# A change to a kernel

A Trainium2 kernel in Tile for eight cores. Each change is traced through the code before it is run; then its result is given, and at the end why.

## The inputs

From the reference program:

~~~python
kernel_name = 'mk_sandwich_d1_jaxref_r8_98fb61'
~~~

The reference program's inputs, by name, type and shape, before any split over the cores:

~~~text
L0_attn_x: bfloat16 [1, 2048, 128]
L0_attn_W_hg: bfloat16 [256, 128]
L0_attn_W_out: bfloat16 [128, 128]
L0_ffn_wqkv: bfloat16 [2, 128, 1536]
L0_ffn_q_scale: bfloat16 [2, 64]
L0_ffn_k_scale: bfloat16 [2, 64]
L0_ffn_wo: bfloat16 [2, 512, 128]
L0_ffn_ln_g: bfloat16 [2, 128]
L0_ffn_ln_b: bfloat16 [2, 128]
L0_ffn_w1: bfloat16 [2, 128, 682]
L0_ffn_b1: bfloat16 [2, 682]
L0_ffn_w2: bfloat16 [2, 341, 128]
L0_ffn_b2: bfloat16 [2, 128]
~~~

## The kernel

This version passes the check below. Lines that stand in the diff are not repeated here, as marked.

~~~python
import numpy as np
import ml_dtypes
import concourse.bass as bass
from concourse import mybir
BF = mybir.dt.bfloat16
F32 = mybir.dt.float32
ACT = mybir.ActivationFunctionType
ALU = mybir.AluOpType
GROUPS = [list(range(8))]
T = 384
OFF = 100
Q0 = 64
W = T - Q0
def input_shard_spec():
    return {}
def _tables():
    e = np.arange(32) * 2.0
    inv = 1.0 / 10000.0 ** (e / 64.0)
    t = np.arange(T, dtype=np.float64)
    f = inv[:, None] * t[None, :]
    base = (e + 0.4 * 64) / (1.4 * 64)
    sc = base[:, None] ** ((t - T // 2) / 32.0)[None, :]
    planes = (8.0 * np.cos(f) * sc, 8.0 * np.sin(f) * sc, np.cos(f) / sc, np.sin(f) / sc)
    tab = np.stack([np.concatenate([m] * 4, 0) for m in planes], 1)
    return tab.astype(ml_dtypes.bfloat16)
def _masks():
    kk = np.arange(128)[:, None]
    i = np.arange(64)[None, :]
    band = (kk - 64 <= i) & (kk >= i)
    m = np.zeros((2, 128, 2, 64))
    for r in range(2):
        for w in (1, 2):
            ok = band.copy()
            if r == 0:
                qpos, kpos = 64 * w + i, 64 * (w - 1) + kk
                ok &= (kpos >= OFF) | (qpos < OFF)
            m[r, :, w - 1, :] = np.where(ok, 0.0, -30000.0)
    g = np.where(band, 0.0, -30000.0)
    return m, g
def kernel(tc, ins, outs):
    nc = tc.nc
    out = outs[0]
    x = ins["L0_attn_x"]
    V, S, G, PE, SP = nc.vector, nc.scalar, nc.gpsimd, nc.tensor, nc.sync
    tab_d = nc.inline_tensor(_tables(), name="rope_tab")
    mdyn, mgen = _masks()
    cst = np.zeros((128, 768), np.float32)
    cst[:, 0:128] = np.eye(128)
    cst[:, 128:256] = np.eye(128) - 1.0 / 128
    cst[:, 256:448] = np.concatenate([mgen] * 3, 1)
    for h in range(4):
        cst[32 * h : 32 * h + 32, 448 + h] = 1.0
    cst[:, 452] = 1.0 / 128
    cst[:, 456:520] = 1.0
    for h in range(4):
        cst[h, 520 + 32 * h : 520 + 32 * h + 32] = 1.0
        cst[4 + h, 648 + 32 * h : 648 + 32 * h + 32] = 1.0
    cst_d = nc.inline_tensor(cst.astype(ml_dtypes.bfloat16), name="cst")
    per = np.zeros((2, 128, 130), np.float32)
    per[:, :, 0:128] = mdyn.reshape(2, 128, 128)
    per[1, :, 128] = 1.0
    per_d = nc.inline_tensor(per.astype(ml_dtypes.bfloat16), name="percore")
    idf_d = nc.inline_tensor(np.eye(128, dtype=np.float32), name="idf")
    with (
        tc.sbuf_pool(name="c", bufs=1) as cp,
        tc.sbuf_pool(name="w", bufs=2) as wp,
        tc.psum_pool(name="px", bufs=1) as pxp,
        tc.psum_pool(name="pb", bufs=2) as pbp,
        tc.psum_pool(name="ps", bufs=3) as psp,
    ):
        def ps(shape, dt=F32):
            return psp.tile(shape, dt, name="ps", tag="ps")
        def big():
            return pbp.tile([128, 2, 512], F32, name="big", tag="big")
        pid = SP.partition_id()
        g0 = nc.s_assert_within(pid * 252 + (1948 - 2048 * ((pid + 7) // 8)), 0, 1948, skip_runtime_bounds_check_because="pid is in 0..7")
# ... lines 77 to 167 stand in the diff
                PE.transpose(pt[:, c, :], whg_n[:, c, :], ident)
            V.tensor_copy(out=whg[:], in_=pt[:])
# ... lines 170 to 235 stand in the diff
                S.activation(out=scr[:, n, :], in_=po[:, n, :], func=ACT.Square, accum_out=qb[:, n : n + 1])
# ... lines 237 to 294 stand in the diff
                        n = 128 if c < 2 else 85
                        o = 341 * g + 128 * c
                        PE.matmul(pb[0:n, 3 * g + c : 3 * g + c + 1], lhsT=w1[:, l, o : o + n], rhs=lbb[:, l : l + 1], start=True, stop=True)
# ... lines 298 to 351 stand in the diff
                    pv = ps([128, 512])
                    PE.matmul(pv[:], lhsT=hs[:, 128 * n : 128 * n + 128], rhs=wqkv[:, l, 1024:1536], start=True, stop=True)
                    S.copy(out=va[:, n, :], in_=pv[:])
                pT = wp.tile([128, 8, W], BF, name="pT")
                oT = wp.tile([128, 4, W], BF, name="oT")
                def sims(c):
                    g, j = c // 2, c % 2
                    px = big()
                    for i in range(2):
                        PE.matmul(px[:, i, 0:W], lhsT=ident, rhs=msk[:].rearrange("p w q -> p (w q)"), start=True, stop=False, skip_group_check=True)
                    for w in range(1, 6):
                        for a in range(2):
                            for i in range(2):
# ... lines 365 to 372 stand in the diff
                    for w in range(1, 6):
                        for i in range(2):
# ... lines 375 to 405 stand in the diff
                    V.tensor_copy(out=XA[:], in_=X[:, Q0:T])
                pc_ = ps([128, T])
                PE.matmul(pc_[:, Q0:T], lhsT=cmat, rhs=h2[:, Q0:T], start=True, stop=True)
                S.activation(out=sq2[:, Q0:T], in_=pc_[:, Q0:T], func=ACT.Square)
                pv = ps([128, 3])
                for n in range(3):
                    PE.matmul(pv[:, n : n + 1], lhsT=sq2[:, 128 * n : 128 * n + 128], rhs=invn, start=True, stop=True)
                r2 = wp.tile([128, 3], BF, name="r2")
                ln_exp(r2[:], pv[:], 3, bias=eps[:])
                S.preload_act_table_set("gelu_and_others")
                pb = ps([128, T])
                for n in range(3):
                    a = Q0 if n == 0 else 0
                    PE.matmul(pb[:, 128 * n + a : 128 * n + 128], lhsT=r2[:, n : n + 1].to_broadcast([128, 128]), rhs=ident[:, a:128], start=True, stop=True, skip_group_check=True)
# ... lines 420 to 426 stand in the diff
                    PE.matmul(pa[0:n, 1, 0:W], lhsT=w1c[:, l, 128 * c : 128 * c + n], rhs=hn[:], start=True, stop=True)
# ... lines 428 to 473 stand in the diff
~~~

## The check

Each version is built for the chip and then run in the instruction-level simulator with its race detector on. The run must end, and the outputs must be finite and agree with the reference within bounds. A version can fail by a data race, a semaphore race, a deadlock, NaN or inf, wrong values, a read of memory that it has not written, or a refusal by the build. The simulator fills memory that was never written with NaN and refuses most reads of bytes that still belong to an earlier tile. Tile gives a tile its slot at its first write; tiles of one tag take their slots in the order in which the code first writes them, while other ready work may be reordered; a deadlock over slots is found when the kernel is built.

## Change 1, to the kernel above

~~~diff
--- before.py
+++ after.py
@@ -77,91 +77,102 @@
         g1 = nc.s_assert_within(pid * 252, 0, 1764, skip_runtime_bounds_check_because="pid is in 0..7")
         first = nc.s_assert_within((pid + 7) // 8, 0, 1, skip_runtime_bounds_check_because="pid is in 0..7")
         xt = cp.tile([128, 3, 128], BF, name="xt")
+        SP.dma_start(out=xt[:, 1:3, :], in_=x[0, bass.ds(g1 + 28, 256), :].rearrange("(n p) d -> p n d", p=128))
         SP.dma_start(out=xt[0:OFF, 0, :], in_=x[0, bass.ds(g0, OFF), :])
         SP.dma_start(out=xt[OFF:128, 0, :], in_=x[0, bass.ds(g1, 28), :])
-        SP.dma_start(out=xt[:, 1:3, :], in_=x[0, bass.ds(g1 + 28, 256), :].rearrange("(n p) d -> p n d", p=128))
-        msk = cp.tile([128, 5, 64], BF, name="msk")
         pc = cp.tile([128, 130], BF, name="pc")
         SP.dma_start(out=pc[:], in_=per_d[bass.ds(first, 1), :, :].rearrange("o p c -> p (o c)"))
         nz = pc[:, 128:129]
+        xr = cp.tile([128, 2, 128], BF, name="xr")
+        SP.dma_start(out=xr[:], in_=x[0, bass.ds(g1 + 28, 256), :].rearrange("(p n) d -> p n d", n=2))
+        cs = cp.tile([128, 776], BF, name="cs")
         whg_n = cp.tile([128, 2, 128], BF, name="whg_n")
+        raw = cp.tile([2, 128], BF, name="raw")
+        rows = cp.tile([2, 4 * 128], BF, name="rows")
+        rows2 = cp.tile([2, 2 * 128 + 682], BF, name="rows2")
+        wout_n = cp.tile([128, 128], BF, name="wout_n")
+        tab = cp.tile([128, 4, T], BF, name="tab")
+        wqkv = cp.tile([128, 2, 1536], BF, name="wqkv")
+        wo = cp.tile([128, 2, 4, 128], BF, name="wo")
+        w1 = cp.tile([128, 2, 682], BF, name="w1")
+        w2 = cp.tile([128, 2, 3, 128], BF, name="w2")
+        b2r = cp.tile([1, 2, 128], BF, name="b2r")
+        idf = cp.tile([128, 128], F32, name="idf")
+        S.dma_start(out=cs[:, 0:768], in_=cst_d[:, :])
         S.dma_start(out=whg_n[:], in_=ins["L0_attn_W_hg"].rearrange("(c p) d -> p c d", p=128))
-        cs = cp.tile([128, 776], BF, name="cs")
-        S.dma_start(out=cs[:, 0:768], in_=cst_d[:, :])
+        S.dma_start(out=raw[:, 0:64], in_=ins["L0_ffn_q_scale"][:, :])
+        S.dma_start(out=raw[:, 64:128], in_=ins["L0_ffn_k_scale"][:, :])
+        S.dma_start(out=tab[:, 2:4, :], in_=tab_d[:, 2:4, :])
+        G.dma_start(out=rows2[:, 0:128], in_=ins["L0_ffn_ln_g"][:, :])
+        G.dma_start(out=rows2[:, 128:256], in_=ins["L0_ffn_ln_b"][:, :])
+        G.dma_start(out=rows2[:, 256:938], in_=ins["L0_ffn_b1"][:, :])
+        SP.dma_start(out=tab[:, 0:2, :], in_=tab_d[:, 0:2, :])
+        SP.dma_start(out=wqkv[:, 0, :], in_=ins["L0_ffn_wqkv"][0, :, :])
+        SP.dma_start(out=wout_n[:], in_=ins["L0_attn_W_out"][:, :])
+        SP.dma_start(out=w1[:], in_=ins["L0_ffn_w1"].rearrange("l p c -> p l c"))
+        SP.dma_start(out=wqkv[:, 1, :], in_=ins["L0_ffn_wqkv"][1, :, :])
+        for l in range(2):
+            SP.dma_start(out=wo[:, l, :, :], in_=ins["L0_ffn_wo"][l, :, :].rearrange("(c p) d -> p c d", p=128))
+        for l in range(2):
+            SP.dma_start(out=w2[:, l, 0:2, :], in_=ins["L0_ffn_w2"][l, 0:256, :].rearrange("(c p) d -> p c d", p=128))
+        SP.dma_start(out=w2[0:85, :, 2, :], in_=ins["L0_ffn_w2"][:, 256:341, :].rearrange("l p d -> p l d"))
+        SP.dma_start(out=b2r[:], in_=ins["L0_ffn_b2"][:, :].rearrange("(o l) d -> o l d", o=1))
+        SP.dma_start(out=idf[:], in_=idf_d[:, :])
         ident = cs[:, 0:128]
         cmat = cs[:, 128:256]
         sel4 = cs[:, 448:452]
         invn = cs[:, 452:453]
         ones64 = cs[:, 456:520]
         hsq, hsk = cs[0:8, 520:648], cs[0:8, 648:776]
-        S.dma_start(out=cs[:, 768:776], in_=cst_d[:, 760:768])
-        wout_n = cp.tile([128, 128], BF, name="wout_n")
-        S.dma_start(out=wout_n[:], in_=ins["L0_attn_W_out"][:, :])
-        wqkv = cp.tile([128, 2, 1536], BF, name="wqkv")
-        for l in range(2):
-            SP.dma_start(out=wqkv[:, l, :], in_=ins["L0_ffn_wqkv"][l, :, :])
-        tab = cp.tile([128, 4, T], BF, name="tab")
-        SP.dma_start(out=tab[:], in_=tab_d[:, :, :])
-        wo = cp.tile([128, 2, 4, 128], BF, name="wo")
-        for l in range(2):
-            SP.dma_start(out=wo[:, l, :, :], in_=ins["L0_ffn_wo"][l, :, :].rearrange("(c p) d -> p c d", p=128))
-        w1 = cp.tile([128, 2, 682], BF, name="w1")
-        SP.dma_start(out=w1[:], in_=ins["L0_ffn_w1"].rearrange("l p c -> p l c"))
-        w2 = cp.tile([128, 2, 3, 128], BF, name="w2")
-        for l in range(2):
-            SP.dma_start(out=w2[:, l, 0:2, :], in_=ins["L0_ffn_w2"][l, 0:256, :].rearrange("(c p) d -> p c d", p=128))
-        SP.dma_start(out=w2[0:85, :, 2, :], in_=ins["L0_ffn_w2"][:, 256:341, :].rearrange("l p d -> p l d"))
-        b2r = cp.tile([1, 2, 128], BF, name="b2r")
-        SP.dma_start(out=b2r[:], in_=ins["L0_ffn_b2"][:, :].rearrange("(o l) d -> o l d", o=1))
-        idf = cp.tile([128, 128], F32, name="idf")
-        SP.dma_start(out=idf[:], in_=idf_d[:, :])
-        raw = cp.tile([2, 128], BF, name="raw")
-        G.dma_start(out=raw[:, 0:64], in_=ins["L0_ffn_q_scale"][:, :])
-        G.dma_start(out=raw[:, 64:128], in_=ins["L0_ffn_k_scale"][:, :])
-        rows = cp.tile([2, 6 * 128 + 682], BF, name="rows")
-        G.dma_start(out=rows[:, 512:640], in_=ins["L0_ffn_ln_g"][:, :])
-        G.dma_start(out=rows[:, 640:768], in_=ins["L0_ffn_ln_b"][:, :])
-        G.dma_start(out=rows[:, 768:1450], in_=ins["L0_ffn_b1"][:, :])
         eps = cp.tile([128, 1], F32, name="eps")
-        V.memset(eps[:], 1e-5)
         onesr = cp.tile([1, W], BF, name="onesr")
-        V.memset(onesr[:], 1.0)
         hs = cp.tile([128, T], BF, name="hs")
-        V.memset(hs[64:128, 0:1], 0.0)
         h2 = cp.tile([128, T], BF, name="h2")
         sq2 = cp.tile([128, T], BF, name="sq2")
-        V.memset(sq2[:, 0:64], 0.0)
-        sqs = {}
-        for g in range(2):
-            for s in range(2):
-                sqs[g, s] = cp.tile([128, 2, T], BF, name=f"sq{g}{s}")
-                if s == 0:
-                    V.memset(sqs[g, s][:, :, 0:64], 0.0)
+        zer = cp.tile([128, T], BF, name="zer")
+        sts = cp.tile([128, 8], F32, name="sts")
+        nzf = cp.tile([128, 1], F32, name="nzf")
+        msk = cp.tile([128, 5, 64], BF, name="msk")
+        sqs = {(g, s): cp.tile([128, 2, T], BF, name=f"sq{g}{s}") for g in range(2) for s in range(2)}
         qk = {(g, s): cp.tile([128, 2, T], BF, name=f"qk{g}{s}") for g in range(2) for s in range(2)}
         X = pxp.tile([128, T], F32, name="X")
         SET6 = "natural_log_exp_and_others"
-        def rstd(dst, src, scale):
-            t = wp.tile([128, 24], F32, name="lnt")
-            n = src.free_size() if hasattr(src, "free_size") else None
-            return t, n
-        def ln_exp(dst, src, n, scale=1.0, bias=None, p0=0):
+        ENG = mybir.EngineType
+        def tcols(n):
+            return slice(0, 128) if n == 0 else slice(127 + n, T, 2)
+        def ln_exp(dst, src, n, scale=1.0, bias=None):
             t = wp.tile([128, 24], F32, name="lnt")
             if bias is None:
-                S.activation(out=t[p0:, 0:n], in_=src, func=ACT.Ln, scale=scale)
+                S.activation(out=t[:, 0:n], in_=src, func=ACT.Ln, scale=scale)
             else:
-                S.activation(out=t[p0:, 0:n], in_=src, func=ACT.Ln, scale=scale, bias=bias)
-            S.activation(out=dst, in_=t[p0:, 0:n], func=ACT.Exp, scale=-0.5)
+                S.activation(out=t[:, 0:n], in_=src, func=ACT.Ln, scale=scale, bias=bias)
+            S.activation(out=dst, in_=t[:, 0:n], func=ACT.Exp, scale=-0.5)
         def ln_stats(srcs):
             st = wp.tile([128, 3, 6], F32, name="st")
             mv = wp.tile([128, 3, 2], F32, name="mv")
-            for n in range(3):
+            for n in (1, 2, 0):
                 V.bn_stats(out=st[:, n, :], in_=srcs(n))
+            for n in (1, 2, 0):
                 V.bn_aggr(out=mv[:, n, :], in_=st[:, n, :])
             r = wp.tile([128, 3], F32, name="r")
             ln_exp(r[:], mv[:, :, 1], 3, bias=eps[:])
             return mv, r
-        with tc.manual_schedule(engines={mybir.EngineType.Activation}):
+        with tc.manual_schedule(engines={ENG.Activation, ENG.DVE, ENG.PE, ENG.Pool}):
             S.preload_act_table_set(SET6)
+            V.memset(eps[:], 1e-5)
+            V.memset(onesr[:], 1.0)
+            V.memset(hs[64:128, 0:1], 0.0)
+            V.memset(sq2[:, 0:64], 0.0)
+            for g in range(2):
+                V.memset(sqs[g, 0][:, :, 0:64], 0.0)
+            V.memset(sts[:, 0:1], 0.0)
+            V.memset(zer[:], 0.0)
+            vpid = V.partition_id()
+            for s in range(2):
+                G.tensor_copy(
+                    out=rows[:, 256 * s : 256 * s + 256].rearrange("l (a h e) -> l a h e", a=2, h=4),
+                    in_=raw[:, 64 * s : 64 * s + 64].rearrange("l (a e) -> l a e", a=2).unsqueeze(2).to_broadcast([2, 2, 4, 32]),
+                )
             whg = cp.tile([128, 2, 128], BF, name="whg")
             pt = ps([128, 2, 128], BF)
             for c in range(2):
@@ -170,66 +181,84 @@
             mv, r = ln_stats(lambda n: xt[:, n, :])
             S.preload_act_table_set("sigmoid_and_others")
             xn = cp.tile([128, 3, 128], BF, name="xn")
-            for n in range(3):
+            pt = ps([128, T], BF)
+            for n in (1, 2, 0):
                 V.tensor_scalar(out=xn[:, n, :], in0=xt[:, n, :], scalar1=mv[:, n, 0:1], scalar2=r[:, n : n + 1], op0=ALU.subtract, op1=ALU.mult)
-            pt = ps([128, 3, 128], BF)
-            for n in range(3):
-                PE.transpose(pt[:, n, :], xn[:, n, :], ident)
+                PE.transpose(pt[:, 128 * n : 128 * n + 128], xn[:, n, :], ident)
             xnT = cp.tile([128, T], BF, name="xnT")
-            V.tensor_copy(out=xnT[:], in_=pt[:].rearrange("p n t -> p (n t)"))
+            V.tensor_copy(out=xnT[:], in_=pt[:])
             ph = big()
             PE.matmul(ph[:, 0, 0:T], lhsT=whg[:, 0, :], rhs=xnT[:], start=True, stop=True)
             PE.matmul(ph[:, 1, 0:T], lhsT=whg[:, 1, :], rhs=xnT[:], start=True, stop=True)
+            vecf = cp.tile([128, 2, 12], F32, name="vecf")
+            pvec = ps([128, 4, 2], BF)
+            for j in range(4):
+                PE.transpose(pvec[:, j, :], rows[:, 128 * j : 128 * j + 128], ident[0:2, 0:2])
+            V.tensor_copy(out=vecf[:, :, 0:4].rearrange("p l j -> p j l"), in_=pvec[:])
+            TA = cp.tile([128, 2, 2, 2, 2, T], BF, name="TA")
+            def tables(E, l, s):
+                E.tensor_scalar(out=TA[:, l, s, 0, :, :], in0=tab[:, 2 * s : 2 * s + 2, :], scalar1=vecf[:, l, 2 * s : 2 * s + 1], scalar2=None, op0=ALU.mult)
+                E.tensor_scalar(out=TA[:, l, s, 1, 0, :], in0=tab[:, 2 * s + 1, :], scalar1=vecf[:, l, 2 * s + 1 : 2 * s + 2], scalar2=-1.0, op0=ALU.mult, op1=ALU.mult)
+                E.tensor_scalar(out=TA[:, l, s, 1, 1, :], in0=tab[:, 2 * s, :], scalar1=vecf[:, l, 2 * s + 1 : 2 * s + 2], scalar2=None, op0=ALU.mult)
+            wsp = cp.tile([128, 2, 2, 2, 2, 128], BF, name="wsp")
+            def split_w(l):
+                src = wqkv[:, l, 0:1024].rearrange("p (s h a e) -> p s h a e", s=4, h=4, a=2)
+                for a in range(2):
+                    G.tensor_copy(
+                        out=wsp[:, l, :, :, a, :].rearrange("p s g (h e) -> p (s g) h e", h=4),
+                        in_=src[:, :, :, a, :],
+                    )
+            split_w(0)
             sh = cp.tile([128, T], BF, name="sh")
             sg = cp.tile([128, T], BF, name="sg")
             at = cp.tile([128, T], F32, name="at")
-            g1_ = cp.tile([128, T], BF, name="g1_")
-            g2_ = cp.tile([128, T], BF, name="g2_")
+            ga = cp.tile([128, T], BF, name="ga")
+            gb = cp.tile([128, T], BF, name="gb")
             bt = cp.tile([128, T], BF, name="bt")
             H = cp.tile([128, 253], F32, name="H")
             hl = cp.tile([128, T], BF, name="hl")
             junk = cp.tile([128, 252], F32, name="junk")
-            for a, b in ((0, 252), (252, T)):
+            def sig(a, b):
                 S.activation(out=sh[:, a:b], in_=ph[:, 0, a:b], func=ACT.Sigmoid)
+                S.activation(out=sg[:, a:b], in_=ph[:, 1, a:b], func=ACT.Sigmoid)
                 S.activation(out=at[:, a:b], in_=ph[:, 1, a:b], func=ACT.Sigmoid, scale=-1.0)
-                S.activation(out=sg[:, a:b], in_=ph[:, 1, a:b], func=ACT.Sigmoid)
-                V.tensor_scalar(out=g1_[:, a:b], in0=sh[:, a:b], scalar1=0.5, scalar2=None, op0=ALU.min)
-                V.scalar_tensor_tensor(out=g2_[:, a:b], in0=ph[:, 0, a:b], scalar=0.0, in1=g1_[:, a:b], op0=ALU.max, op1=ALU.add)
-                if a == 0:
-                    V.tensor_tensor(out=at[:, OFF : OFF + 1], in0=at[:, OFF : OFF + 1], in1=nz, op=ALU.mult)
-                    V.tensor_scalar(out=junk[:], in0=at[:, 0:252], scalar1=1.0, scalar2=None, op0=ALU.mult, op1=ALU.mult, accum_out=H[:, 252:253])
-                V.tensor_tensor(out=bt[:, a:b], in0=g2_[:, a:b], in1=sg[:, a:b], op=ALU.mult)
-                if a == 0:
-                    V.tensor_tensor_scan(out=H[:, 0:252], data0=at[:, 0:252], data1=bt[:, 0:252], initial=0.0, op0=ALU.mult, op1=ALU.add)
+            def gb_(a, b):
+                V.tensor_scalar(out=ga[:, a:b], in0=sh[:, a:b], scalar1=0.5, scalar2=None, op0=ALU.min)
+                V.scalar_tensor_tensor(out=gb[:, a:b], in0=ph[:, 0, a:b], scalar=0.0, in1=ga[:, a:b], op0=ALU.max, op1=ALU.add)
+                V.tensor_tensor(out=bt[:, a:b], in0=gb[:, a:b], in1=sg[:, a:b], op=ALU.mult)
+            sig(0, 252)
+            gb_(0, 252)
+            V.tensor_tensor(out=at[:, OFF : OFF + 1], in0=at[:, OFF : OFF + 1], in1=nz, op=ALU.mult)
+            V.tensor_tensor_scan(out=H[:, 0:252], data0=at[:, 0:252], data1=bt[:, 0:252], initial=0.0, op0=ALU.mult, op1=ALU.add)
+            V.tensor_scalar(out=junk[:], in0=at[:, 0:252], scalar1=1.0, scalar2=None, op0=ALU.mult, op1=ALU.mult, accum_out=H[:, 252:253])
             every = cp.tile([128, 8, 2], F32, name="every")
             with tc.collective(replica_groups=GROUPS, shared_outs=[every[:]], sems=1) as cc:
                 (recv,) = cc.sems
                 inc = cc.remote_dma_broadcast_einops(every[:], H[:, 251:253], remote_sem=recv, repeat="R p f -> S p R f")
                 cc.wait_inc(recv, inc, acquire=[every[:]])
+            sig(252, T)
             S.preload_act_table_set(SET6)
             S.copy(out=hl[:, 0:252], in_=H[:, 0:252])
-            V.tensor_tensor_scan(out=hl[:, 252:T], data0=at[:, 252:T], data1=bt[:, 252:T], initial=H[:, 251:252], op0=ALU.mult, op1=ALU.add)
-            zer = cp.tile([128, T], BF, name="zer")
-            G.memset(zer[:], 0.0)
-            cpr = cp.tile([128, T], BF, name="cpr")
-            V.tensor_tensor_scan(out=cpr[:], data0=at[:], data1=zer[:], initial=1.0, op0=ALU.mult, op1=ALU.add)
             wout = cp.tile([128, 128], BF, name="wout")
             pt = ps([128, 128])
             PE.matmul(pt[:], lhsT=wout_n[:], rhs=cmat, start=True, stop=True)
             S.copy(out=wout[:], in_=pt[:])
+            gb_(252, T)
+            V.tensor_tensor_scan(out=hl[:, 252:T], data0=at[:, 252:T], data1=bt[:, 252:T], initial=H[:, 251:252], op0=ALU.mult, op1=ALU.add)
+            cpr = cp.tile([128, T], BF, name="cpr")
+            V.tensor_tensor_scan(out=cpr[:], data0=at[:], data1=zer[:], initial=1.0, op0=ALU.mult, op1=ALU.add)
             po = ps([128, 3, 128])
             for n in range(3):
-                PE.matmul(po[:, n, :], lhsT=hl[:, 128 * n : 128 * n + 128], rhs=wout[:], start=(n == 0), stop=False, skip_group_check=True)
-            sts = cp.tile([128, 8], F32, name="sts")
-            V.memset(sts[:, 0:1], 0.0)
+                PE.matmul(po[:, n, :], lhsT=hl[:, tcols(n)], rhs=wout[:], start=(n == 0), stop=False, skip_group_check=True)
             V.tensor_tensor_scan(out=sts[:, 1:8], data0=every[:, 0:7, 1], data1=every[:, 0:7, 0], initial=0.0, op0=ALU.mult, op1=ALU.add)
-            vpid = V.partition_id()
+            woutc = cp.tile([128, 128], BF, name="woutc")
             carry = cp.tile([128, 1], F32, name="carry")
             V.tensor_copy(out=carry[:], in_=sts[:, bass.ds(vpid, 1)])
-            woutc = cp.tile([128, 128], BF, name="woutc")
             V.tensor_scalar(out=woutc[:], in0=wout[:], scalar1=carry[:], scalar2=None, op0=ALU.mult)
             for n in range(3):
-                PE.matmul(po[:, n, :], lhsT=cpr[:, 128 * n : 128 * n + 128], rhs=woutc[:], start=False, stop=(n == 2), skip_group_check=True)
+                PE.matmul(po[:, n, :], lhsT=cpr[:, tcols(n)], rhs=woutc[:], start=False, stop=(n == 2), skip_group_check=True)
+            tables(V, 0, 1)
+            tables(V, 0, 0)
             qb = cp.tile([128, 3], F32, name="qb")
             scr = cp.tile([128, 3, 128], BF, name="scr")
             for n in range(3):
@@ -237,58 +266,39 @@
             rb = cp.tile([128, 3], F32, name="rb")
             ln_exp(rb[:], qb[:], 3, scale=1.0 / 128, bias=eps[:])
             x1 = cp.tile([128, 3, 128], F32, name="x1")
-            for n in range(3):
-                V.scalar_tensor_tensor(out=x1[:, n, :], in0=po[:, n, :], scalar=rb[:, n : n + 1], in1=xt[:, n, :], op0=ALU.mult, op1=ALU.add)
+            for n in (1, 2, 0):
+                V.scalar_tensor_tensor(out=x1[:, n, :], in0=po[:, n, :], scalar=rb[:, n : n + 1], in1=xt[:, 0, :] if n == 0 else xr[:, n - 1, :], op0=ALU.mult, op1=ALU.add)
             mv, r = ln_stats(lambda n: x1[:, n, :])
-            y = cp.tile([128, 3, 128], BF, name="y")
-            for n in range(3):
-                V.tensor_scalar(out=y[:, n, :], in0=x1[:, n, :], scalar1=mv[:, n, 0:1], scalar2=r[:, n : n + 1], op0=ALU.subtract, op1=ALU.mult)
-            for n in range(3):
-                PE.matmul(X[:, 128 * n : 128 * n + 128], lhsT=y[:, n, :], rhs=ident, start=(n == 0), stop=False, skip_group_check=True)
+            V.tensor_copy(out=nzf[:], in_=nz)
             V.tensor_copy(out=msk[:, 0:2, :], in_=pc[:, 0:128].rearrange("p (w q) -> p w q", q=64))
             V.tensor_copy(out=msk[:, 2:5, :], in_=cs[:, 256:448].rearrange("p (w q) -> p w q", q=64))
-            for s in range(2):
-                G.tensor_copy(
-                    out=rows[:, 256 * s : 256 * s + 256].rearrange("l (a h e) -> l a h e", a=2, h=4),
-                    in_=raw[:, 64 * s : 64 * s + 64].rearrange("l (a e) -> l a e", a=2).unsqueeze(2).to_broadcast([2, 2, 4, 32]),
-                )
-            pvec = ps([128, 12, 2], BF)
-            for j in range(6):
-                PE.transpose(pvec[:, j, :], rows[:, 128 * j : 128 * j + 128], ident[0:2, 0:2])
-            for g in range(2):
+            y = cp.tile([128, 3, 128], BF, name="y")
+            for i, n in enumerate((1, 2, 0)):
+                V.tensor_scalar(out=y[:, n, :], in0=x1[:, n, :], scalar1=mv[:, n, 0:1], scalar2=r[:, n : n + 1], op0=ALU.subtract, op1=ALU.mult)
+                PE.matmul(X[:, tcols(n)], lhsT=y[:, n, :], rhs=ident, start=(i == 0), stop=False, skip_group_check=True)
+            split_w(1)
+            for s in (1, 0):
+                tables(G, 1, s)
+            w1c = cp.tile([128, 2, 682], BF, name="w1c")
+            b1e = cp.tile([128, 2, 6], F32, name="b1e")
+            lbb = cp.tile([128, 2], BF, name="lbb")
+            def vec2():
+                pv = ps([128, 8, 2], BF)
+                for j in range(2):
+                    PE.transpose(pv[:, j, :], rows2[:, 128 * j : 128 * j + 128], ident[0:2, 0:2])
+                for g in range(2):
+                    for c in range(3):
+                        n = 128 if c < 2 else 85
+                        o = 256 + 341 * g + 128 * c
+                        PE.transpose(pv[0:n, 2 + 3 * g + c, :], rows2[:, o : o + n], ident[0:2, 0:2])
+                V.tensor_copy(out=vecf[:, :, 4:6].rearrange("p l j -> p j l"), in_=pv[:, 0:2, :])
+                V.tensor_copy(out=lbb[:], in_=pv[:, 1, :])
                 for c in range(3):
                     n = 128 if c < 2 else 85
-                    o = 768 + 341 * g + 128 * c
-                    PE.transpose(pvec[0:n, 6 + 3 * g + c, :], rows[:, o : o + n], ident[0:2, 0:2])
-            vecf = cp.tile([128, 2, 12], F32, name="vecf")
-            V.tensor_copy(out=vecf[:, :, 0:6].rearrange("p l j -> p j l"), in_=pvec[:, 0:6, :])
-            lbb = cp.tile([128, 2], BF, name="lbb")
-            V.tensor_copy(out=lbb[:], in_=pvec[:, 5, :])
-            for c in range(3):
-                n = 128 if c < 2 else 85
-                V.tensor_copy(out=vecf[0:n, :, 6 + c :: 3][:, :, 0:2].rearrange("p l j -> p j l"), in_=pvec[0:n, 6 + c :: 3, :][:, 0:2, :])
-            wsp = cp.tile([128, 2, 2, 2, 2, 128], BF, name="wsp")
-            TA = cp.tile([128, 2, 2, 2, 2, T], BF, name="TA")
-            w1c = cp.tile([128, 2, 682], BF, name="w1c")
-            b1e = cp.tile([128, 2, 6], F32, name="b1e")
-            for l in range(2):
-                src = wqkv[:, l, 0:1024].rearrange("p (s h a e) -> p s h a e", s=4, h=4, a=2)
-                for a in range(2):
-                    G.tensor_copy(
-                        out=wsp[:, l, :, :, a, :].rearrange("p s g (h e) -> p (s g) h e", h=4),
-                        in_=src[:, :, :, a, :],
-                    )
-                for s in range(2):
-                    G.tensor_scalar(out=TA[:, l, s, 0, :, :], in0=tab[:, 2 * s : 2 * s + 2, :], scalar1=vecf[:, l, 2 * s : 2 * s + 1], scalar2=None, op0=ALU.mult)
-                    G.tensor_scalar(out=TA[:, l, s, 1, 0, :], in0=tab[:, 2 * s + 1, :], scalar1=vecf[:, l, 2 * s + 1 : 2 * s + 2], scalar2=-1.0, op0=ALU.mult, op1=ALU.mult)
-                    G.tensor_scalar(out=TA[:, l, s, 1, 1, :], in0=tab[:, 2 * s, :], scalar1=vecf[:, l, 2 * s + 1 : 2 * s + 2], scalar2=None, op0=ALU.mult)
+                    V.tensor_copy(out=vecf[0:n, :, 6 + c :: 3][:, :, 0:2].rearrange("p l j -> p j l"), in_=pv[0:n, 2 + c :: 3, :][:, 0:2, :])
             def ffn_prep(l):
                 w1g = wp.tile([128, 682], BF, name="w1g")
-                G.tensor_scalar(out=w1g[:], in0=w1[:, l, :], scalar1=vecf[:, l, 4:5], scalar2=None, op0=ALU.mult)
-                for a, b in ((0, 341), (341, 682)):
-                    pcm = ps([128, 512])
-                    PE.matmul(pcm[:, 0 : b - a], lhsT=cmat, rhs=w1g[:, a:b], start=True, stop=True)
-                    V.tensor_copy(out=w1c[:, l, a:b], in_=pcm[:, 0 : b - a])
+                V.tensor_scalar(out=w1g[:], in0=w1[:, l, :], scalar1=vecf[:, l, 4:5], scalar2=None, op0=ALU.mult)
                 pb = ps([128, 6])
                 for g in range(2):
                     for c in range(3):
@@ -298,54 +308,67 @@
                 for c in range(3):
                     n = 128 if c < 2 else 85
                     V.tensor_tensor(out=b1e[0:n, l, c::3], in0=pb[0:n, c::3], in1=vecf[0:n, l, 6 + c :: 3], op=ALU.add)
+                for a, b in ((0, 341), (341, 682)):
+                    pcm = ps([128, 512])
+                    PE.matmul(pcm[:, 0 : b - a], lhsT=cmat, rhs=w1g[:, a:b], start=True, stop=True)
+                    V.tensor_copy(out=w1c[:, l, a:b], in_=pcm[:, 0 : b - a])
             def shift(dst, lo):
                 a = max(lo, 1)
                 S.copy(out=dst[0:64, lo:T], in_=X[0:64, lo:T])
-                V.tensor_copy(out=dst[64:128, a:T], in_=X[64:128, a - 1 : T - 1])
-                V.tensor_tensor(out=dst[64:128, OFF : OFF + 1], in0=dst[64:128, OFF : OFF + 1], in1=nz[64:128, :], op=ALU.mult)
-            ffn_prep(0)
+                S.copy(out=dst[64:128, a:T], in_=X[64:128, a - 1 : T - 1])
+                S.activation(out=dst[64:128, OFF : OFF + 1], in_=X[64:128, OFF - 1 : OFF], func=ACT.Copy, scale=nzf[64:128, :])
             for l in range(2):
                 K0 = 64 * l
-                shift(hs, K0)
-                sums = {}
-                ssp = {}
+                pj, ab, sums, ssp, tps = {}, {}, {}, {}, {}
+                def lo_(s):
+                    return Q0 if s == 0 else K0
                 def proj(g, s):
-                    lo = Q0 if s == 0 else K0
-                    pq = big()
+                    pj[g, s] = big()
                     for a in range(2):
-                        PE.matmul(pq[:, a, lo:T], lhsT=wsp[:, l, s, g, a, :], rhs=hs[:, lo:T], start=True, stop=True)
-                    sq = sqs[g, s]
-                    S.activation(out=sq[:, :, lo:T], in_=pq[:, :, lo:T], func=ACT.Square)
-                    ab = wp.tile([128, 2, T], BF, name="ab")
-                    S.copy(out=ab[:, :, lo:T], in_=pq[:, :, lo:T])
+                        PE.matmul(pj[g, s][:, a, lo_(s) : T], lhsT=wsp[:, l, s, g, a, :], rhs=hs[:, lo_(s) : T], start=True, stop=True)
+                def evac(g, s):
+                    ab[g, s] = wp.tile([128, 2, T], BF, name="ab")
+                    S.copy(out=ab[g, s][:, :, lo_(s) : T], in_=pj[g, s][:, :, lo_(s) : T])
+                def square(E, g, s):
+                    d = sqs[g, s][:, :, lo_(s) : T]
+                    if E is S:
+                        S.activation(out=d, in_=pj[g, s][:, :, lo_(s) : T], func=ACT.Square)
+                    else:
+                        E.tensor_tensor(out=d, in0=ab[g, s][:, :, lo_(s) : T], in1=ab[g, s][:, :, lo_(s) : T], op=ALU.mult)
+                def ssq(g, s):
                     if s == 1:
                         ssp[g] = ps([128, 3, 8])
                     for n in range(3):
                         for a in range(2):
-                            PE.matmul(ssp[g][:, n, 4 * s : 4 * s + 4], lhsT=sq[:, a, 128 * n : 128 * n + 128], rhs=sel4, start=(a == 0), stop=(a == 1), skip_group_check=True)
-                    tp = []
+                            PE.matmul(ssp[g][:, n, 4 * s : 4 * s + 4], lhsT=sqs[g, s][:, a, 128 * n : 128 * n + 128], rhs=sel4, start=(a == 0), stop=(a == 1), skip_group_check=True)
+                def prods(g, s):
+                    lo = lo_(s)
+                    tps[g, s] = []
                     for a in range(2):
                         t = wp.tile([128, 2, T], BF, name=f"tp{a}")
-                        V.tensor_tensor(out=t[:, :, lo:T], in0=ab[:, a, lo:T].unsqueeze(1).to_broadcast([128, 2, T - lo]), in1=TA[:, l, s, a, :, lo:T], op=ALU.mult)
-                        tp.append(t)
-                    sm = wp.tile([128, 2, T], BF, name=f"sm{g}{s}", bufs=1)
-                    G.tensor_tensor(out=sm[:, :, lo:T], in0=tp[0][:, :, lo:T], in1=tp[1][:, :, lo:T], op=ALU.add)
-                    sums[g, s] = sm
-                def norm(g):
+                        V.tensor_tensor(out=t[:, :, lo:T], in0=ab[g, s][:, a, lo:T].unsqueeze(1).to_broadcast([128, 2, T - lo]), in1=TA[:, l, s, a, :, lo:T], op=ALU.mult)
+                        tps[g, s].append(t)
+                def add(E, g, s):
+                    lo = lo_(s)
+                    sums[g, s] = wp.tile([128, 2, T], BF, name=f"sm{g}{s}", bufs=1)
+                    E.tensor_tensor(out=sums[g, s][:, :, lo:T], in0=tps[g, s][0][:, :, lo:T], in1=tps[g, s][1][:, :, lo:T], op=ALU.add)
+                rns, rTs = {}, {}
+                def norm1(g):
                     ss = wp.tile([128, 24], F32, name="ss")
                     V.tensor_scalar(out=ss[:], in0=ssp[g][:].rearrange("p n h -> p (n h)"), scalar1=1e-24, scalar2=None, op0=ALU.max)
-                    rn = wp.tile([128, 3, 8], BF, name="rn")
-                    ln_exp(rn[:].rearrange("p n h -> p (n h)"), ss[:], 24)
+                    rns[g] = wp.tile([128, 3, 8], BF, name="rn")
+                    ln_exp(rns[g][:].rearrange("p n h -> p (n h)"), ss[:], 24)
+                def norm2(g):
                     prt = ps([8, T], BF)
                     for n in range(3):
-                        PE.transpose(prt[:, 128 * n : 128 * n + 128], rn[:, n, :], ident)
-                    rT = wp.tile([8, T], BF, name="rT")
-                    V.tensor_copy(out=rT[:], in_=prt[:])
-                    for s in (1, 0):
-                        lo = Q0 if s == 0 else K0
-                        pb = ps([128, T])
-                        PE.matmul(pb[:, lo:T], lhsT=hsq if s == 0 else hsk, rhs=rT[:, lo:T], start=True, stop=True)
-                        V.tensor_tensor(out=qk[g, s][:, :, lo:T], in0=pb[:, lo:T].unsqueeze(1).to_broadcast([128, 2, T - lo]), in1=sums[g, s][:, :, lo:T], op=ALU.mult)
+                        PE.transpose(prt[:, 128 * n : 128 * n + 128], rns[g][:, n, :], ident)
+                    rTs[g] = wp.tile([8, T], BF, name="rT")
+                    V.tensor_copy(out=rTs[g][:], in_=prt[:])
+                def norm3(g, s):
+                    lo = lo_(s)
+                    pb = ps([128, T])
+                    PE.matmul(pb[:, lo:T], lhsT=hsq if s == 0 else hsk, rhs=rTs[g][:, lo:T], start=True, stop=True)
+                    V.tensor_tensor(out=qk[g, s][:, :, lo:T], in0=pb[:, lo:T].unsqueeze(1).to_broadcast([128, 2, T - lo]), in1=sums[g, s][:, :, lo:T], op=ALU.mult)
                 va = wp.tile([128, 3, 512], BF, name="va")
                 vb = wp.tile([128, 2, 512], BF, name="vb")
                 def vproj(n):
@@ -365,8 +388,9 @@
                                 p = 64 * j + 32 * i
                                 PE.matmul(px[:, i, 64 * (w - 1) : 64 * w], lhsT=qk[g, 1][p : p + 32, a, 64 * (w - 1) : 64 * (w + 1)], rhs=qk[g, 0][p : p + 32, a, 64 * w : 64 * (w + 1)], start=False, stop=(w == 5 and a == 1), skip_group_check=True, tile_position=(p, 0))
                     S.activation(out=pT[:, 2 * c : 2 * c + 2, :], in_=px[:, :, 0:W], func=ACT.Exp)
-                def attnout(c):
-                    po = big()
+                pos = {}
+                def attn_mm(c):
+                    po = pos[c] = big()
                     for i in range(2):
                         h = 2 * c + i
                         PE.matmul(po[64 * i : 64 * i + 64, 1, 0:W], lhsT=ones64, rhs=pT[:, h, :], start=True, stop=True, skip_group_check=True)
@@ -375,31 +399,69 @@
                             h = 2 * c + i
                             vv = va[:, (w - 1) // 2, :] if w % 2 else vb[:, w // 2 - 1, :]
                             PE.matmul(po[64 * i : 64 * i + 64, 0, 64 * (w - 1) : 64 * w], lhsT=vv[:, 64 * h : 64 * h + 64], rhs=pT[:, h, 64 * (w - 1) : 64 * w], start=True, stop=True, skip_group_check=True)
-                    rc = wp.tile([128, W], F32, name="rc")
-                    V.reciprocal(out=rc[:], in_=po[:, 1, 0:W])
-                    V.tensor_tensor(out=oT[:, c, :], in0=po[:, 0, 0:W], in1=rc[:], op=ALU.mult)
+                def attn_norm(c):
+                    ld = wp.tile([128, W], F32, name="ld")
+                    S.activation(out=ld[:], in_=pos[c][:, 1, 0:W], func=ACT.Ln)
+                    rc = wp.tile([128, W], BF, name="rc")
+                    S.activation(out=rc[:], in_=ld[:], func=ACT.Exp, scale=-1.0)
+                    V.tensor_tensor(out=oT[:, c, :], in0=pos[c][:, 0, 0:W], in1=rc[:], op=ALU.mult)
+                def wo_mm(c):
+                    PE.matmul(X[:, Q0:T], lhsT=wo[:, l, c, :], rhs=oT[:, c, :], start=False, stop=(c == 3), skip_group_check=True)
+                shift(hs, K0)
                 proj(0, 1)
+                evac(0, 1)
                 proj(0, 0)
+                square(S, 0, 1)
+                evac(0, 0)
+                prods(0, 1)
+                add(G, 0, 1)
+                ssq(0, 1)
                 vproj(0)
-                norm(0)
+                square(V, 0, 0)
+                ssq(0, 0)
+                prods(0, 0)
+                add(G, 0, 0)
+                proj(1, 1)
+                norm1(0)
+                evac(1, 1)
+                norm2(0)
                 vproj(1)
                 vproj(2)
                 SP.dma_start(out=vb[0:64, :, :], in_=va[64:128, 0:2, :])
                 SP.dma_start(out=vb[64:128, :, :], in_=va[0:64, 1:3, :])
-                proj(1, 1)
+                square(S, 1, 1)
+                ssq(1, 1)
+                prods(1, 1)
+                add(G, 1, 1)
+                norm3(0, 1)
+                norm3(0, 0)
                 proj(1, 0)
+                evac(1, 0)
+                square(V, 1, 0)
+                ssq(1, 0)
                 sims(0)
-                norm(1)
+                prods(1, 0)
+                add(V, 1, 0)
+                norm1(1)
                 sims(1)
-                attnout(0)
+                norm2(1)
+                attn_mm(0)
+                norm3(1, 1)
+                norm3(1, 0)
+                attn_norm(0)
                 sims(2)
-                attnout(1)
+                attn_mm(1)
+                attn_norm(1)
                 sims(3)
-                attnout(2)
-                attnout(3)
-                PE.matmul(X[:, Q0:T], lhsT=b2r[:, l, :], rhs=onesr[:], start=False, stop=False, skip_group_check=True) if False else None
+                attn_mm(2)
+                attn_norm(2)
+                attn_mm(3)
+                attn_norm(3)
+                if l == 0:
+                    vec2()
+                    ffn_prep(0)
                 for c in range(4):
-                    PE.matmul(X[:, Q0:T], lhsT=wo[:, l, c, :], rhs=oT[:, c, :], start=False, stop=(c == 3), skip_group_check=True)
+                    wo_mm(c)
                 shift(h2, Q0)
                 if l == 1:
                     XA = cp.tile([128, W], F32, name="XA")
@@ -420,7 +482,8 @@
                 hn = wp.tile([128, W], BF, name="hn")
                 V.tensor_tensor(out=hn[:], in0=pb[:, Q0:T], in1=h2[:, Q0:T], op=ALU.mult)
                 hg = wp.tile([128, 3, W], BF, name="hg")
-                for c in range(3):
+                pas = []
+                def up(c):
                     n = 128 if c < 2 else 85
                     pa = big()
                     PE.matmul(pa[0:n, 0, 0:W], lhsT=w1c[:, l, 341 + 128 * c : 341 + 128 * c + n], rhs=hn[:], start=True, stop=True)
@@ -428,46 +491,59 @@
                     gg = wp.tile([128, W], BF, name="gg")
                     S.activation(out=gg[0:n, :], in_=pa[0:n, 0, 0:W], func=ACT.Gelu, bias=b1e[0:n, l, 3 + c : 4 + c])
                     V.scalar_tensor_tensor(out=hg[0:n, c, :], in0=pa[0:n, 1, 0:W], scalar=b1e[0:n, l, c : c + 1], in1=gg[0:n, :], op0=ALU.add, op1=ALU.mult)
+                up(0)
+                up(1)
+                if l == 0:
+                    PE.matmul(X[:, Q0:T], lhsT=b2r[:, l, :], rhs=onesr[:], start=False, stop=False, skip_group_check=True)
+                    PE.matmul(X[:, Q0:T], lhsT=w2[:, l, 0, :], rhs=hg[:, 0, :], start=False, stop=False, skip_group_check=True)
+                up(2)
                 S.preload_act_table_set(SET6)
                 if l == 0:
-                    PE.matmul(X[:, Q0:T], lhsT=b2r[:, l, :], rhs=onesr[:], start=False, stop=False, skip_group_check=True)
-                    for c in range(3):
+                    for c in (1, 2):
                         n = 128 if c < 2 else 85
                         PE.matmul(X[:, Q0:T], lhsT=w2[0:n, l, c, :], rhs=hg[0:n, c, :], start=False, stop=(c == 2), skip_group_check=True)
                     ffn_prep(1)
             fin = cp.tile([128, 3, 128], BF, name="fin")
-            pf = ps([128, 3, 128])
+            pfs = {n: ps([128, 128]) for n in range(3)}
+            def fcols(n):
+                return slice(96 - Q0, 128 - Q0) if n == 0 else slice(127 + n - Q0, W, 2)
             spans = ((1, 0), (2, 0), (0, 96))
             for n, p0 in spans:
-                c0 = 128 * n + p0 - Q0
-                m = 128 - p0
-                PE.matmul(pf[p0:128, n, :], lhsT=XA[:, c0 : c0 + m], rhs=idf[:], start=(n == 1), stop=False, skip_group_check=True)
-                PE.matmul(pf[p0:128, n, :], lhsT=onesr[:, 0:m], rhs=b2r[:, 1, :], start=False, stop=False, skip_group_check=True)
+                pf = pfs[n][p0:128, :]
+                PE.matmul(pf, lhsT=XA[:, fcols(n)], rhs=idf[:], start=True, stop=False, skip_group_check=True)
+                PE.matmul(pf, lhsT=onesr[:, 0 : 128 - p0], rhs=b2r[:, 1, :], start=False, stop=False, skip_group_check=True)
+            for c in range(3):
+                k = 128 if c < 2 else 85
+                for n, p0 in spans:
+                    PE.matmul(pfs[n][p0:128, :], lhsT=hg[0:k, c, fcols(n)], rhs=w2[0:k, 1, c, :], start=False, stop=(c == 2), skip_group_check=True)
             st = cp.tile([128, 3, 6], F32, name="stf")
             mv = cp.tile([128, 3, 2], F32, name="mvf")
             r = cp.tile([128, 3], F32, name="rf")
-            V.memset(mv[0:96, 0, :], 1.0)
-            for n, p0 in spans:
-                c0 = 128 * n + p0 - Q0
-                m = 128 - p0
-                for c in range(3):
-                    k = 128 if c < 2 else 85
-                    PE.matmul(pf[p0:128, n, :], lhsT=hg[0:k, c, c0 : c0 + m], rhs=w2[0:k, 1, c, :], start=False, stop=(c == 2), skip_group_check=True)
-                V.bn_stats(out=st[p0:128, n, :], in_=pf[p0:128, n, :])
+            fo = cp.tile([128, 3, 128], F32, name="fo")
+            def stats(n, p0):
+                V.bn_stats(out=st[p0:128, n, :], in_=pfs[n][p0:128, :])
                 V.bn_aggr(out=mv[p0:128, n, :], in_=st[p0:128, n, :])
-            ln_exp(r[:], mv[:, :, 1], 3, bias=eps[:])
-            fo = cp.tile([128, 3, 128], F32, name="fo")
-            for n, p0 in spans:
-                V.tensor_scalar(out=fo[p0:128, n, :], in0=pf[p0:128, n, :], scalar1=mv[p0:128, n, 0:1], scalar2=r[p0:128, n : n + 1], op0=ALU.subtract, op1=ALU.mult)
+            def apply(n, p0):
+                V.tensor_scalar(out=fo[p0:128, n, :], in0=pfs[n][p0:128, :], scalar1=mv[p0:128, n, 0:1], scalar2=r[p0:128, n : n + 1], op0=ALU.subtract, op1=ALU.mult)
                 V.tensor_tensor(out=fin[p0:128, n, :], in0=fo[p0:128, n, :], in1=x1[p0:128, n, :], op=ALU.add)
+            stats(1, 0)
+            stats(2, 0)
+            ln_exp(r[:, 1:3], mv[:, 1:3, 1], 2, bias=eps[:])
+            stats(0, 96)
+            t0 = cp.tile([128, 1], F32, name="t0")
+            S.activation(out=t0[96:128, :], in_=mv[96:128, 0, 1:2], func=ACT.Ln, bias=eps[96:128, :])
+            S.activation(out=r[96:128, 0:1], in_=t0[96:128, :], func=ACT.Exp, scale=-0.5)
+            apply(1, 0)
+            apply(2, 0)
             allf = cp.tile([128, 8, 256], BF, name="allf")
             with tc.collective(replica_groups=GROUPS, shared_outs=[allf[:]], sems=1) as cc:
                 (recv,) = cc.sems
                 inc = cc.remote_dma_broadcast_einops(allf[:], fin[:, 1:3, :].rearrange("p n d -> p (n d)"), remote_sem=recv, repeat="R p f -> S p R f")
                 cc.wait_inc(recv, inc, acquire=[allf[:]])
+            apply(0, 96)
             o2 = out[0, :, :]
             SP.dma_start(out=o2[0:28, :], in_=fin[OFF:128, 0, :])
-            SP.dma_start(out=o2[28:284, :].rearrange("(n p) d -> p n d", p=128), in_=allf[:, 0, :].rearrange("p (n d) -> p n d", d=128))
-            body = o2[284:2048, :].rearrange("(r t) d -> t r d", t=252)
-            SP.dma_start(out=body[0:124, :, :], in_=allf[4:128, 1:8, 0:128])
-            S.dma_start(out=body[124:252, :, :], in_=allf[:, 1:8, 128:256])
+            SP.dma_start(out=o2[28:284, :].rearrange("(p j) d -> p (j d)", j=2), in_=fin[:, 1:3, :].rearrange("p n d -> p (n d)"))
+            body = o2[284:2048, :].rearrange("(r p j) d -> p r (j d)", p=126, j=2)
+            SP.dma_start(out=body[:, 0:4, :], in_=allf[2:128, 1:5, :])
+            S.dma_start(out=body[:, 4:7, :], in_=allf[2:128, 5:8, :])
~~~

### Trace

**Step 1. The hunks, in order.**
- Loads: `xt` DMAs reordered; new `xr`; `rows` shrinks to 512 columns and `rows2` is added; `tab` is split over S and SP; `cs[:, 0:768]` stays; `cs[:, 768:776]` is among the removed lines.
- Setup: memsets move inside `manual_schedule`, which now also holds DVE, PE and Pool; new tiles `zer`, `sts`, `nzf`; new `tcols`.
- Attention part: `tcols(n)` strided slices; `x1` adds `xr`; `vecf`, `TA` and `wsp` are built earlier.
- `vec2`, `ffn_prep`: tag `ps`. `shift`: all on S.
- Layer loop: `proj`, `evac`, `square`, `ssq`, `prods`, `add`, `norm1` to `norm3`, `attn_mm`, `attn_norm`; tags `big` (2), `ps` (3), `ab`, `tp0`, `tp1`.
- End: `up`, three `pfs`, split statistics, new output views.

**Step 2. Constants in `cs`.** The array is `cst = np.zeros((128, 768), np.float32)`, but the tile is `cp.tile([128, 776], BF, name="cs")`. The loop writes `cst[4 + h, 648 + 32 * h : 648 + 32 * h + 32]`. For h=0 that is 648:680, for h=1 680:712, for h=2 712:744, and for h=3 744:776, which numpy clips to 744:768. The width 776 is thus eight columns more than the source holds. Before the change those eight came from `S.dma_start(out=cs[:, 768:776], in_=cst_d[:, 760:768])`, which repeats the ones of row 7. Does another line now write columns 768 to 775? The only write to `cs` after the change is `S.dma_start(out=cs[:, 0:768], in_=cst_d[:, :])`; every other mention of `cs` is a read or a view, and no memset of it exists. The ranges marked as left out stand in the diff, so the list is complete. The columns stay unwritten.

**Step 3. Who reads them.** `hsq, hsk = cs[0:8, 520:648], cs[0:8, 648:776]`. `hsq` ends at 648 and is safe. `hsk` is 128 columns wide and includes 768 to 775. `norm3(0, 1)` executes `PE.matmul(pb[:, lo:T], lhsT=hsq if s == 0 else hsk, rhs=rTs[g][:, lo:T], ...)`. With s=1 the stationary operand is [8, 128], of which columns 120 to 127 are unwritten. A matmul computes `lhsT.T @ rhs`, so if the read were let through, `pb` partitions 120 to 127 would take the NaN fill, and `qk[0, 1]` with them. The read recurs at g=1 and in layer 1. Nothing makes it conditional: l=0 reaches `norm3(0, 1)` on every core.

**Step 4. Does the build or an earlier instruction stop first? `big` slots.** PE order is proj 01, 00, 11, 10, then sims 0, sims 1, attn_mm 0. `proj(1, 1)` needs the slot of `pj[0, 1]`, whose readers are `evac(0, 1)` and `square(S, 0, 1)`, both earlier on S. `square(V, 0, 0)` reads `ab`, not PSUM, so `pj[0, 0]` is released by `evac(0, 0)`, before `proj(1, 0)`. `sims(0)` takes the slot of `pj[1, 1]`, read by `evac(1, 1)` and `square(S, 1, 1)`. `attn_mm(1)` needs `pos[0]`, freed by `attn_norm(0)`, which stands earlier on S and V. No reader of a needed slot is queued behind the writer that needs it.

**Step 5. `ps` and work tags.** First trip: `ssp[0]`, `pv` of vproj(0), `prt`, then `pv` of vproj(1), whose slot comes from the S copy of vproj(0). `norm1(0)` on V needs `ssq(0, 0)`, which PE reaches before `proj(1, 1)`. `ab` has two slots; its third tile, at `evac(1, 1)`, needs `prods(0, 1)`, earlier on V. The third `tp0` and `tp1`, in `prods(1, 1)`, need `add(G, 0, 1)`, ahead of it on G. The last use is `pfs`, three tiles for three slots after the earlier readers. A cycle does not appear before the read.

**Step 6. Strided tokens.** `tcols(1)` is 128:384:2 and `tcols(2)` is 129:384:2, 128 columns each. Row p of `po[:, n, :]` is local token 128+2p+(n-1). `xr` loads `"(p n) d -> p n d"`, the same token, and `xr[:, n - 1, :]` picks it. The identity matmul writes `X[:, tcols(n)]` back in natural order. The first, n=1 with `start=(i == 0)`, clears the bank's bits; the Trainium skill's PSUM page says later matmuls without that flag overwrite where the bit is clear, so the three disjoint column sets are sound.

**Step 7. Other new reads.** `rows` 0:512 is filled by the two G copies from `raw` before its four transposes. `rows2` offsets 256+341g+128c end at 256+341+256+85 = 938, its width. `nzf` is written before `shift`, and `sts[:, 0:1]` and `zer` are set at the start. `r[96:128, 0:1]` comes from its own Ln and Exp, so the removed `V.memset(mv[0:96, 0, :], 1.0)` has no remaining reader.

**Step 8. Output.** `allf[2:128, 1:5, :]` starts at p=2, i.e. token 280+4=284 for rank 1, and 126 pairs make 252 rows: consistent. Rows 28:284 now come from each core's own `fin`, where rank 0's slot stood before. On another core that would differ, but rows 0:28 already came from the local `fin` in the passing code, which fits core 0's output being the one compared. This is less certain than step 3, and later.

**Step 9. Weighing.** The one certain fault is the dropped eight-column load. Its first use is in layer 0 at `norm3(0, 1)`, on every schedule, ahead of any output. Since the bytes were never written, the forecast is a refused read of unwritten memory; NaN would be the symptom if the read were let through.

Verdict before the run: it reads memory that it has not written, or goes out of bounds (chance of passing: 4 in 100).

### Result

The version read memory that it had not written, or went out of bounds.

~~~text
concourse.bass_interp.WorkerFailure: Worker process crashed during simulation: 1 (exit code 1), 2 (exit code 1), 3 (exit code 1), 4 (exit code 1), 5 (exit code 1), 6 (exit code 1), 7 (exit code 1), 8 (exit code 1)
Worker 1 raised RuntimeError: Attempt to read data for sbuf tensor cs_119 (id: 9) accessed memory that's partially uninitialized
(The other workers' errors are in this exception's `raised`, and on stderr.)
~~~

## Trying a fix

Steps 2 and 3 found this fault. The message's sbuf tensor `cs_119` is the tile `cs`, 776 columns wide; "partially uninitialized" fits columns 768 to 775, which only the removed load filled and which `hsk` passes to the matmul in `norm3(0, 1)`.

~~~diff
--- before.py
+++ after.py
@@ -100,4 +100,5 @@
         idf = cp.tile([128, 128], F32, name="idf")
         S.dma_start(out=cs[:, 0:768], in_=cst_d[:, :])
+        S.dma_start(out=cs[:, 768:776], in_=cst_d[:, 760:768])
         S.dma_start(out=whg_n[:], in_=ins["L0_attn_W_hg"].rearrange("(c p) d -> p c d", p=128))
         S.dma_start(out=raw[:, 0:64], in_=ins["L0_ffn_q_scale"][:, :])
~~~

The restored load fills columns 768 to 775 with the ones of row 7, so `hsk` is fully written and the read is allowed. It adds no tile and no slot, and its bytes are disjoint from the first load's. The risk is a second fault behind the first: a slot cycle would already have stopped the build, but the strided tokens, the late `apply(0, 96)` and the new output rows have not been checked by values yet. Chance of passing: 85 in 100.

The patched version passed the check.

The run confirms that restoring the load ends the refused read and that the reordered kernel agrees with the reference; the patched version was not run on a chip. The patch cures the fault, because `hsk` reads written bytes in all eight rows. It takes back one removed line and gives up only the saving of that small DMA. The other hunks passed together, and none was proven alone.

## Why change 1 failed

The deciding rule is the simulator's refusal to read bytes that were never written; the check's description states it and the message shows it. Before the change these lines were protected by `S.dma_start(out=cs[:, 768:776], in_=cst_d[:, 760:768])`, on which the `hsk` read already depended.

A chip would be harmed too (not run). By the code, columns 120 to 127 of the stationary operand would be whatever SBUF held, and partitions 120 to 127 of `pb`, then of `qk[g, 1]`, would carry it in both layers.

The trace in hindsight. The forecast was right, and steps 2 and 3 decided it.

One side remark in step 5 is false: "`add(G, 0, 1)`, ahead of it on G" is said of `prods(1, 1)`, which runs on V. The `tp` slot is therefore freed across engines, by a G add whose only inputs come from `prods(0, 1)`, earlier on V. Step 1 also errs in calling `zer` and `sts` new tiles: both stood in the first kernel, further down, and only `nzf` of the three is new.

Also in step 5, that the vproj(1) slot "comes from the S copy of vproj(0)" is a guess: `ssp[0]` is released as well, by `norm1(0)`.

The patched version keeps the slot order, the strided tokens and the local `fin` output, so its pass settles the doubts of steps 4 to 8 for this check.

To carry over. When loads are merged or reordered, add up the columns that the remaining writes cover against the tile's declared width and every view of it. Check also that the numpy source is as wide as its slices, since a slice past the end is clipped silently.
